# A change to a kernel

A Trainium2 kernel in Tile for eight cores. Each change is traced through the code before it is run; then its result is given, and at the end why.

## The inputs

The reference program's inputs, by name, type and shape, before any split over the cores:

~~~text
x: bfloat16 [64, 256, 128]
adj: bfloat16 [256, 256]
L0_gnn_w3_w: bfloat16 [128, 256]
L0_gnn_w3_b: bfloat16 [128]
L0_gnn_u3_w: bfloat16 [128, 128]
L0_gnn_u3_b: bfloat16 [128]
L0_gnn_w4_w: bfloat16 [128, 256]
L0_gnn_w4_b: bfloat16 [128]
L0_gnn_w5_w: bfloat16 [128, 256]
L0_gnn_w5_b: bfloat16 [128]
L0_gnn_u5_w: bfloat16 [128, 128]
L0_gnn_u5_b: bfloat16 [128]
L1_gnn_Theta1: bfloat16 [640, 128]
L1_gnn_bias: bfloat16 [128]
L2_gnn_weight: bfloat16 [128, 128]
L2_gnn_bias: bfloat16 [128]
L3_gnn_b_lin: bfloat16 [256]
L3_gnn_a: bfloat16 [256]
~~~

## The kernel

This version passes the check below. Parts that the changes do not touch are left out, as marked.

~~~python
import concourse.tile as tile
from concourse import mybir
AL = mybir.AluOpType
AF = mybir.ActivationFunctionType
BF = mybir.dt.bfloat16
F32 = mybir.dt.float32
I32 = mybir.dt.int32
AX = mybir.AxisListType
GROUPS = [[0],[1],[2],[3],[4,5],[6,7]]
class Buf:
    def __init__(self, kind, owner=None):
        self.kind, self.owner = kind, owner
        self.slot = self.t = None
        self.writers, self.readers, self.open = [], [], False
class Op:
    def __init__(self, eng, cost, fn, reads, writes, prio, after=()):
        self.eng, self.cost, self.fn, self.prio, self.mode = eng, cost, fn, prio, "full"
        self.bufs = list(dict.fromkeys(list(reads) + list(writes)))
        deps = list(after)
        for b in reads:
            deps += b.writers
        for b in writes:
            deps += b.writers + b.readers
        for b in reads:
            b.readers.append(self)
        for b in writes:
            b.writers.append(self)
        self.deps = list(dict.fromkeys(d for d in deps if d is not self))
        self.end = None
        self.group = int(prio) - 10 if 10.0 <= prio < 20.0 else None
class Ext:
    eng = "ext"
    def __init__(self, end):
        self.end = end
SLACK = 0.1
LAT = {"ext": 0.0, "PE": 0.2, "ACT": 0.17, "DVE": 0.16, "Pool": 0.17, "DMA": 1.1}
class Sched:
    def __init__(self):
        self.slots, self.free = {}, {}
        self.t = dict.fromkeys(["PE", "ACT", "DVE", "Pool", "DMA"], 0.0)
        self.pending, self.order, self.held = [], [], {}
        self.sources = []
        self.started = False
        self.crit = 10.0
        self.chain_slots, self.chaining = [], False
        self.mode = "full"
    def op(self, eng, cost, fn, reads=(), writes=(), prio=10.0, after=()):
        o = Op(eng, cost, fn, reads, writes, prio, after)
        self.pending.append(o)
        return o
    def can_alloc(self, b):
        n = len(self.free[b.kind])
        if b.kind == "P" and b.owner is not None:
            lead = b.owner == min((o.group for o in self.pending if o.group is not None), default=None)
            return n >= ((1 if lead else 2) if self.held.get(b.owner) else (2 if lead else 4))
        return n >= 1
    def ready(self, o):
        r = 0.0
        for d in o.deps:
            if d.end is None:
                return None
            r = max(r, d.end + (0.0 if d.eng == o.eng != "Pool" else LAT[d.eng] + (SLACK if self.started else 0.0)))
        for b in o.bufs:
            if b.slot is None:
                if not self.can_alloc(b):
                    return None
                r = max(r, min(self.free[b.kind])[0])
        return r
    def place(self, o, eng, start):
        for b in o.bufs:
            if b.slot is None:
                fr = self.free[b.kind]
                pick = min(fr)
# ... lines 74 to 84 left out
        self.t[eng] = o.end
        self.order.append(o)
        if o in self.pending:
            self.pending.remove(o)
        for b in o.bufs:
            self.maybe_release(b)
    def maybe_release(self, b):
        users = b.writers + b.readers
        if b.slot is None or b.open or any(u.end is None for u in users) or getattr(b, "done", False):
            return
        b.done = True
        when = max(u.end + LAT[u.eng] for u in users)
        if self.chaining and b.kind == "P" and b.slot >= 4:
            self.chain_slots.append(when)
        else:
            self.free[b.kind].append((when, b.slot))
        if b.kind == "P":
            self.held[b.owner] -= 1
    def run(self):
        while True:
            best = None
            for o in self.pending:
                r = self.ready(o)
                if r is None:
                    continue
                if isinstance(o.eng, tuple):
                    engs = o.eng[:1] if self.started else o.eng
                else:
                    engs = (o.eng,)
                eng = min(engs, key=lambda e: max(r, self.t[e]) + (o.cost[e] if isinstance(o.cost, dict) else o.cost)
                          + (0.4 if e == "ACT" and o.prio != self.crit and len(engs) > 1 else 0.0))
                s = max(r, self.t[eng])
                pr = o.prio
                if eng == "PE" and o.group is not None and self.started:
                    pr = 3.0 + 0.1 * o.group
                key = (round(s, 3), pr)
                if best is None or key < best[0]:
                    best = (key, o, eng, s)
            for src in self.sources:
                got = src(self)
                if got is not None:
                    s, eng, make = got
                    key = (round(s, 3), 4.0 if eng == "PE" else 1000.0)
                    if best is None or key < best[0]:
                        best = (key, make, eng, s)
            if best is None:
                break
            key, o, eng, s = best
            if not self.started and isinstance(o, Op) and o.prio != self.crit:
                c = o.cost[eng] if isinstance(o.cost, dict) else o.cost
                for q in self.pending:
                    if q.prio == self.crit and (q.eng == eng or (isinstance(q.eng, tuple) and q.eng[0] == eng)):
                        r = self.ready(q)
                        if r is not None and r < s + c - 0.1:
                            o, s = q, max(r, self.t[eng])
                            break
            if not isinstance(o, Op):
                o = o()
            self.place(o, eng, s)
        assert not self.pending, [(o.eng, o.prio) for o in self.pending[:10]]
    def emit(self):
        for o in self.order:
            if o.fn is not None:
                o.fn(o.eng)
def ca(n, ptr=0, src=61):
    return (src + n) / 1200 + 0.093 * ptr
def cd(n):
    return (66 + n) / 960
def cm(n):
    return n / 1950
def input_shard_spec():
    return {"x": (("core_a", "core_b", "hbm"), None, None)}
def kernel(tc, ins, outs):
    nc = tc.nc
    out = outs[0]
    NB = 8
    group_of = {b: (g, i) for g, bs in enumerate(GROUPS) for i, b in enumerate(bs)}
    S = Sched()
    with (
        tc.sbuf_pool(name="const", bufs=1) as cp,
        tc.sbuf_pool(name="state", bufs=1) as sp,
        tc.psum_pool(name="pp", bufs=1) as pp,
    ):
        for kind, n, cols, dt in [("R", 9, 4096, BF), ("A", 5, 2048, BF), ("T", 30, 512, BF), ("D", 2, 1024, BF), ("U", 4, 512, F32), ("C", 16, 8, F32), ("O", 8, 256, BF)]:
            S.slots[kind] = [sp.tile([128, cols], dt, name=f"{kind}{i}") for i in range(n)]
            S.free[kind] = [(0.0, i) for i in range(n)]
        S.slots["P"] = [pp.tile([128, 512], F32, name=f"bank{i}") for i in range(8)]
        chain = S.slots["P"][4:]
        S.free["P"] = [(0.0, i) for i in range(8)]
        every = [sp.tile([128, 8, 2, 128], BF, name=f"every{b}") for b in range(NB)]
        xv = ins["x"][:, :, :].rearrange("b (k p) d -> p b k d", p=128)
        arrive, n_load = {}, 0
        def load(key, dst, src, dur=0.2):
            nonlocal n_load
            nc.sync.dma_start(out=dst, in_=src)
            arrive[key] = Ext(max(2.3, 2.3 + 0.37 * n_load + dur))
            n_load += 1
        xN = [sp.tile([128, len(bs), 2, 128], BF, name=f"xN{g}") for g, bs in enumerate(GROUPS)]
        adjN = cp.tile([128, 2, 256], BF, name="adjN")
        adjE = cp.tile([128, 2, 256], BF, name="adjE")
        wraw = cp.tile([128, 8, 128], BF, name="wraw")
        bias_raw = cp.tile([128, 11], BF, name="bias_raw")
        theta = cp.tile([128, 5, 128], BF, name="theta")
        w2l = cp.tile([128, 128], BF, name="w2l")
        b2row = cp.tile([128, 128], BF, name="b2row")
        blrow = cp.tile([128, 256], BF, name="blrow")
        def load_x(g):
            load(f"x{g}", xN[g][:], xv[:, GROUPS[g][0]:GROUPS[g][-1] + 1])
        def load_w(nm):
            src = ins[f"L0_gnn_{nm}_w"][:, :]
            if nm[0] == "w":
                i = int(nm[1]) - 3
                load(nm, wraw[:, 2 * i:2 * i + 2, :], src.rearrange("o (s d) -> o s d", s=2))
            else:
                load(nm, wraw[:, 6 if nm == "u3" else 7, :], src)
        def load_b(i, nm):
            load(nm, bias_raw[:, i:i + 1], ins[nm][:].rearrange("(p o) -> p o", o=1))
        def row(ap, n):
            return ap.rearrange("(o d) -> o d", o=1).broadcast_to([128, n])
        load_x(0)
        load("adjN", adjN[:], ins["adj"][:, :].rearrange("(t p) w -> p t w", p=128))
        for nm in ["w4", "u3", "w3", "w5", "u5"]:
            load_w(nm)
        for i, nm in enumerate(["L0_gnn_w3_b", "L0_gnn_u3_b", "L0_gnn_w4_b", "L0_gnn_w5_b", "L0_gnn_u5_b"]):
            load_b(i, nm)
        for g in range(1, len(GROUPS)):
            load_x(g)
        load("theta", theta[:], ins["L1_gnn_Theta1"][:, :].rearrange("(s f) o -> f s o", f=128))
        load_b(5, "L1_gnn_bias")
        load_b(6, "L2_gnn_bias")
        load("w2l", w2l[:], ins["L2_gnn_weight"][:, :])
        load("b2row", b2row[:], row(ins["L2_gnn_bias"][:], 128))
        load("bl", bias_raw[:, 7:9], ins["L3_gnn_b_lin"][:].rearrange("(h p) -> p h", p=128))
        load("a", bias_raw[:, 9:11], ins["L3_gnn_a"][:].rearrange("(h p) -> p h", p=128))
        load("adjE", adjE[:], ins["adj"][:, :].rearrange("(p k) w -> p k w", k=2))
        load("blrow", blrow[:], row(ins["L3_gnn_b_lin"][:], 256))
        ident = cp.tile([128, 128], BF, name="ident")
        cent = cp.tile([128, 128], BF, name="cent")
        id125 = cp.tile([128, 128], BF, name="id125")
        idhalf = cp.tile([128, 128], BF, name="idhalf")
        meanm = cp.tile([128, 128], BF, name="meanm")
        onesm = cp.tile([128, 128], BF, name="onesm")
        halfm = cp.tile([128, 128], BF, name="halfm")
        mhalf = cp.tile([128, 4], F32, name="mhalf")
        def diag(t, base, fill):
            nc.gpsimd.memset(t[:], base)
            nc.gpsimd.affine_select(out=t[:], in_=t[:], compare_op=AL.not_equal, fill=fill,
                                    base=0, pattern=[[-1, 128]], channel_multiplier=1)
        diag(ident, 0.0, 1.0)
        diag(cent, -1.0 / 128, 1.0 - 1.0 / 128)
        nc.vector.memset(meanm[:], 1.0 / 128)
        nc.vector.memset(mhalf[:], -0.5)
        diag(idhalf, 0.0, 0.5)
        nidhalf = cp.tile([128, 128], BF, name="nidhalf")
        diag(nidhalf, 0.0, -0.5)
        diag(id125, 0.0, 1.25)
        nc.gpsimd.memset(onesm[:], 1.0)
        nc.gpsimd.memset(halfm[:], 0.5)
        SEL = cp.tile([128, 16, 2], BF, name="SEL")
        DEL = cp.tile([128, 16, 2], BF, name="DEL")
        for r in range(4):
            nc.gpsimd.tensor_copy(SEL[32 * r:32 * r + 32].rearrange("p m k -> p (m k)"), ident[32 * r:32 * r + 32, 32 * r:32 * r + 32])
        nc.gpsimd.tensor_copy(DEL[:, 0:1], SEL[:, 0:1])
        nc.gpsimd.tensor_tensor(DEL[:, 1:16], SEL[:, 1:16], SEL[:, 0:15], AL.subtract)
        bias = cp.tile([128, 11], F32, name="bias")
        bz = cp.tile([128, 3], F32, name="bz")
        nbl = cp.tile([128, 2], F32, name="nbl")
        b1 = bias[:, 5:6]
        b2 = bias[:, 6:7]
        Z = cp.tile([128, 2, 63], BF, name="Z")
        nc.gpsimd.memset(Z[:], 0.0)
        L = cp.tile([128, 2, 128], BF, name="L")
        nc.gpsimd.memset(L[:], 0.25)
        adjT = cp.tile([128, 2, 256], BF, name="adjT")
        wT = cp.tile([128, 5, 128], BF, name="wT")
        th = cp.tile([128, 3, 128], BF, name="th")
        tht = cp.tile([128, 128], F32, name="tht")
        consts = Ext(3.0)
        arr = lambda *k: [consts] + [arrive[x] for x in k]
        ready = {}
        def f_adjT(p):
            for s in range(2):
                for t in range(2):
                    nc.tensor.matmul(p.t[:, t * 256 + s * 128:t * 256 + (s + 1) * 128], adjN[:, s, t * 128:(t + 1) * 128], ident[:], start=True, stop=True, skip_group_check=True)
        def setup_adjT():
            p = Buf("P")
            S.op("PE", cm(512), lambda e: f_adjT(p), [], [p], 9.0, arr("adjN"))
            ready["adjT"] = [S.op("DVE", cd(512), lambda e: nc.vector.tensor_copy(adjT[:].rearrange("p t n -> p (t n)"), p.t[:]), [p], [], 9.0)]
        def setup_w(key, dst, parts):
            p = Buf("P")
            def fn(e):
                for i, (srcs, idm) in enumerate(parts):
                    for j, x in enumerate(srcs):
                        nc.tensor.matmul(p.t[:, i * 128:(i + 1) * 128], wraw[:, x, :], idm[:], start=j == 0, stop=j == len(srcs) - 1, skip_group_check=True)
            n = len(parts) * 128
            S.op("PE", cm(2 * n), fn, [], [p], 10.05, arr(*key))
            o = S.op("DVE", cd(n), lambda e: nc.vector.tensor_copy(dst, p.t[:, 0:n].rearrange("p (a b) -> p a b", b=128)), [p], [], 10.05)
            for k in key:
                ready[k] = [o]
        def f_bias0(e):
            nc.vector.tensor_copy(bias[:, 0:5], bias_raw[:, 0:5])
            nc.vector.tensor_tensor(bz[:, 0:1], bias[:, 0:1], bias[:, 1:2], AL.add)
            nc.vector.tensor_tensor(bz[:, 1:2], bias[:, 2:3], bias[:, 1:2], AL.add)
            nc.vector.tensor_tensor(bz[:, 2:3], bias[:, 3:4], bias[:, 4:5], AL.add)
            nc.vector.tensor_scalar(bz[:, 0:2], bz[:, 0:2], 0.5, None, AL.mult)
        def f_bias1(e):
            nc.vector.tensor_copy(bias[:, 5:11], bias_raw[:, 5:11])
            nc.vector.tensor_scalar(nbl[:], bias[:, 7:9], -1.0, None, AL.mult)
            for h in range(2):
                nc.vector.tensor_copy(Z[:, h, 31:32], bias_raw[:, 9 + h:10 + h])
                nc.vector.tensor_scalar(L[:, h, :], L[:, h, :], bias[:, 9 + h:10 + h], None, AL.mult)
        def f_th(e):
            nc.gpsimd.tensor_tensor(th[:, 1, :], theta[:, 1, :], theta[:, 3, :], AL.add)
            nc.gpsimd.tensor_tensor(tht[:], theta[:, 2, :], theta[:, 4, :], AL.add)
            nc.gpsimd.tensor_tensor(th[:, 0, :], theta[:, 0, :], tht[:], AL.subtract)
            nc.gpsimd.tensor_tensor(th[:, 2, :], tht[:], tht[:], AL.add)
        setup_adjT()
        setup_w(("w4", "u3"), wT[:, 1:4:2, :], [((2, 3), ident), ((6,), ident)])
        setup_w(("w3",), wT[:, 0:1, :], [((0, 1), ident)])
        setup_w(("w5", "u5"), wT[:, 2:5:2, :], [((4, 5), ident), ((7,), idhalf)])
        ready["bz"] = [S.op("DVE", 0.37, f_bias0, [], [], 10.05, arr("L0_gnn_w3_b", "L0_gnn_u3_b", "L0_gnn_w4_b", "L0_gnn_w5_b", "L0_gnn_u5_b"))]
        ready["bias"] = [S.op("DVE", 0.7, f_bias1, [], [], 10.06, arr("L1_gnn_bias", "L2_gnn_bias", "bl", "a"))]
        ready["th"] = [S.op("Pool", 1.55, f_th, [], [], 10.06, arr("theta"))]
        T_ = lambda: Buf("T")
        C_ = lambda: Buf("C")
        xF, h4T, h4N = {}, {}, {}
        def mmseq(ps, terms):
            for i, (lhsT, rhs) in enumerate(terms):
                nc.tensor.matmul(ps, lhsT, rhs, start=i == 0, stop=i == len(terms) - 1, skip_group_check=True)
        def front(g):
            GB = len(GROUPS[g])
            T, Q = GB * 256, GB * 2
            pr = 10.0 + g
            qs = [slice(q * 128, (q + 1) * 128) for q in range(Q)]
            P_ = lambda: Buf("P", owner=g)
            def nb(b, q):
                return b.t[:, q * 128:(q + 1) * 128]
            def pe(cols, fn, reads, dst, needs=()):
                S.op("PE", cm(cols), lambda e: fn(), reads, [dst], pr, [o for k in needs for o in ready.get(k) or [arrive[k]]])
            def gemm(terms, needs=()):
                p = P_()
                if g > 1:
                    pe(T * len(terms), lambda: mmseq(p.t[:, 0:T], [(w, x.t[:, 0:T]) for w, x in terms]), [x for _, x in terms], p, needs)
                    return p
                for i, (w, x) in enumerate(terms):
                    pe(T, lambda i=i, w=w, x=x: nc.tensor.matmul(p.t[:, 0:T], w, x.t[:, 0:T], start=i == 0, stop=i == len(terms) - 1, skip_group_check=True), [x], p, needs)
                return p
            def perq(terms, reads, p=None):
                p = p or P_()
                def fn():
                    for q in range(Q):
                        mmseq(p.t[:, qs[q]], [f(q) for f in terms])
                def one(i, f):
                    for q in range(Q):
                        lhsT, rhs = f(q)
                        nc.tensor.matmul(p.t[:, qs[q]], lhsT, rhs, start=i == 0 and q == 0, stop=i == len(terms) - 1, skip_group_check=True)
                if len(reads) == len(terms) and g <= 1:
                    for i, f in enumerate(terms):
                        pe(T, lambda i=i, f=f: one(i, f), [reads[i]], p)
                else:
                    pe(T * len(terms), fn, reads, p)
                return p
            def evac(p, dst=None, fast=True):
                dst = dst or T_()
                def fn(e):
                    (nc.scalar.copy if e == "ACT" else nc.vector.tensor_copy)(dst.t[:, 0:T], p.t[:, 0:T])
                S.op(("ACT", "DVE"), {"ACT": ca(T), "DVE": cd(T)}, fn, [p], [dst], pr)
                return dst
            def act(p, func, bias=None, scale=1.0, needs=()):
                dst = T_()
                kw = {} if bias is None else {"bias": bias}
                S.op("ACT", ca(T, bias is not None), lambda e: nc.scalar.activation(dst.t[:, 0:T], p.t[:, 0:T], func, scale=scale, **kw), [p], [dst], pr, [o for k in needs for o in ready[k]])
                return dst
            def tt(a, b, op, pool=False):
                dst = T_()
                eng = "Pool" if pool else "DVE"
                S.op(eng, 0.08 + T / 600 if pool else cd(T / 2), lambda e: (nc.gpsimd if pool else nc.vector).tensor_tensor(dst.t[:, 0:T], a.t[:, 0:T], b.t[:, 0:T], op), [a, b], [dst], pr)
                return dst
            def rsqrt(sq, col, fl, op, vp):
                def fn():
                    for q in range(Q):
                        nc.tensor.matmul(vp.t[:, q:q + 1], sq.t[:, qs[q]], col, start=True, stop=True, skip_group_check=True)
                pe(60 * Q, fn, [sq], vp)
                v, rs = C_(), C_()
                S.op("DVE", 0.075, lambda e: nc.vector.tensor_scalar(v.t[:, 0:Q], vp.t[:, 0:Q], fl, None, op), [vp], [v], pr)
                S.op("Pool", 0.32 + 0.165 * Q, lambda e: nc.gpsimd.tensor_tensor(rs.t[:, 0:Q], v.t[:, 0:Q], mhalf[:, 0:Q], AL.pow), [v], [rs], pr)
                return rs
            def q3(ap):
                return ap.rearrange("p (q d) -> p q d", d=128)
            def scaled(x, rs, func):
                dst = T_()
                op0, v = (AL.max, 0.0) if func == AF.Relu else (AL.mult, 1.0)
                def fn(e):
                    if e == "DVE":
                        nc.vector.scalar_tensor_tensor(q3(dst.t[:, 0:T]), q3(x.t[:, 0:T]), v, rs.t[:, 0:Q].unsqueeze(2).broadcast_to([128, Q, 128]), op0, AL.mult)
                        return
                    for q in range(Q):
                        nc.scalar.activation(nb(dst, q), x.t[:, qs[q]], func, scale=rs.t[:, q:q + 1])
                S.op(("ACT", "DVE"), {"ACT": Q * ca(128, 1), "DVE": cd(T)}, fn, [x, rs], [dst], pr)
                return dst
            def layernorm(xs):
                xc = gemm([(cent[:], x) for x in xs])
                sq = act(xc, AF.Square)
                xn = perq([lambda q, x=x: (x.t[:, qs[q]], cent[:]) for x in xs], xs)
                rs = rsqrt(sq, meanm[:, 0:1], 1e-5, AL.add, xc)
                dn = scaled(xn, rs, AF.Relu)
                p = perq([lambda q: (nb(dn, q), ident[:])], [dn])
                return evac(p), dn
            def agg(hN, A):
                p = P_()
                def fn():
                    for b in range(GB):
                        mmseq(p.t[:, b * 256:(b + 1) * 256], [(nb(hN, 2 * b + t), A[:, t, :]) for t in range(2)])
                pe(2 * T, fn, [hN], p, ["adjT"])
                return p
            p = P_()
            def xt():
                for q in range(Q):
                    nc.tensor.matmul(p.t[:, qs[q]], xN[g][:, q // 2, q % 2, :], ident[:], start=True, stop=True, skip_group_check=True)
            pe(T, xt, [], p, [f"x{g}"])
            xT = evac(p)
            hT, hN = layernorm([xT])
            for step in range(5):
                mT = evac(agg(hN, adjT))
                r = act(gemm([(wT[:, 3, :], hT), (wT[:, 1, :], mT)], ["w4"]), AF.Tanh, bz[:, 1:2], 0.5, ["bz"])
                z = act(gemm([(wT[:, 3, :], hT), (wT[:, 0, :], mT)], ["w3"]), AF.Tanh, bz[:, 0:1], 0.5)
                rh = tt(r, hT, AL.mult)
                hv = act(gemm([(wT[:, 2, :], mT), (wT[:, 4, :], hT), (wT[:, 4, :], rh)], ["w5"]), AF.Tanh, bz[:, 2:3])
                if g > 99:
                    parts = [hT, hv, tt(tt(hv, hT, AL.subtract), z, AL.mult)]
                    if step < 4:
                        hT = evac(gemm([(idhalf[:], x) for x in parts]))
                        hN = evac(perq([lambda q, x=hT: (nb(x, q), ident[:])], [hT]))
                    else:
                        xT = evac(gemm([(ident[:], xT)] + [(idhalf[:], x) for x in parts]))
                    continue
                zh = tt(z, hT, AL.mult, pool=g > 0)
                zv = tt(z, hv, AL.mult)
                parts = [(hT, idhalf), (zh, nidhalf), (hv, idhalf), (zv, idhalf)]
                if step < 4:
                    hN = evac(perq([lambda q, x=x, i=i: (x.t[:, qs[q]], i[:]) for x, i in parts], [x for x, _ in parts]))
                    hT = evac(gemm([(i[:], x) for x, i in parts]))
                else:
                    xT = evac(gemm([(ident[:], xT)] + [(i[:], x) for x, i in parts]))
            h, hn = layernorm([xT])
            m = agg(hn, adjN)
            m2 = P_()
            def nat_agg(hn=hn):
                for b in range(GB):
                    for k in range(2):
                        mmseq(m2.t[:, (2 * b + k) * 128:(2 * b + k + 1) * 128],
                              [(adjN[:, t, k * 128:(k + 1) * 128], nb(hn, 2 * b + t)) for t in range(2)])
            pe(2 * T, nat_agg, [hn], m2)
            x1n = evac(m2)
            x1 = evac(m)
            x2 = evac(agg(x1n, adjN))
            o1 = act(gemm([(th[:, 0, :], h), (th[:, 1, :], x1), (th[:, 2, :], x2)], ["th"]), AF.Relu, b1, needs=["bias"])
            h, hn = layernorm([xT, o1])
            y = evac(agg(hn, adjT))
            ps = gemm([(w2l[:], h), (w2l[:], y)], ["w2l", "b2row", "adjE", "blrow"])
            sq = act(ps, AF.Square, b2)
            yn = perq([lambda q: (meanm[:], b2row[:]), lambda q: (nb(h, q), w2l[:]), lambda q: (nb(y, q), w2l[:])], [h, y])
            rs = rsqrt(sq, onesm[:, 0:1], 1e-24, AL.max, ps)
            yb = scaled(yn, rs, AF.Identity)
            px = perq([lambda q, x=xT: (ident[:], nb(x, q)), lambda q: (ident[:], nb(o1, q)), lambda q: (nb(yb, q), ident[:])], [xT, o1, yb])
            xF[g] = evac(px)
            h4T[g], h4N[g] = layernorm([xF[g]])
            for b_ in (xF[g], h4T[g], h4N[g]):
                b_.open = True
        class Batch:
            def __init__(self, b):
                self.b, self.left, self.units, self.prepped, self.closed = b, 64, [], False, False
                self.g, self.bl = group_of[b]
                self.m_of, self.n_red = {}, 0
            def prep(self):
                g, bl = self.g, self.bl
                pr = 1.0 + self.b * 0.1
                ups, sp_ = Buf("P"), Buf("P")
                self.sp = sp_
                hT = h4T[g]
                def lin(dst, t):
                    hb = hT.t[:, bl * 256:(bl + 1) * 256]
                    for h in range(2):
                        nc.tensor.matmul(dst.t[:, h * 256:(h + 1) * 256], adjT[:, t, h * 128:(h + 1) * 128], hb, start=True, stop=True, skip_group_check=True)
                S.op("PE", cm(512), lambda e: lin(ups, 0), [hT], [ups], pr)
                S.op("PE", cm(512), lambda e: lin(sp_, 1), [hT], [sp_], pr)
                self.nu, self.sd, self.uN = Buf("T"), Buf("D"), Buf("T" if self.chain else "U")
                self.keep = (self.nu, self.sd, self.uN) + (() if self.chain else (sp_,))
                def uv(h):
                    return ups.t[:, h * 256:(h + 1) * 256].rearrange("p (g m k) -> p g m k", k=2, g=4)
                def f_nu(h, sign):
                    lo, hi = (0, 2 * self.split[h][0]) if sign > 0 else (2 * self.split[h][0], 32 - self.split[h][2])
                    if hi > lo:
                        nv = self.nuv(h).rearrange("p m g k -> p g m k")
                        nc.scalar.activation(nv[:, :, lo:hi], uv(h)[:, :, lo:hi], AF.Identity,
                                             bias=(bias[:, 7 + h:8 + h] if sign > 0 else nbl[:, h:h + 1]), scale=float(sign))
                def f_uf(h):
                    lo = 32 - self.split[h][2]
                    if lo < 32:
                        nc.scalar.activation(self.ufv(h)[:, :, lo:32], uv(h)[:, :, lo:32], AF.Identity, bias=bias[:, 7 + h:8 + h])
                for h in range(2):
                    S.op("ACT", 0.24, lambda e, h=h: f_nu(h, 1), [ups], [self.nu], pr)
                    S.op("ACT", 0.24, lambda e, h=h: f_nu(h, -1), [ups], [self.nu], pr)
                    S.op("ACT", ca(512), lambda e, h=h: nc.scalar.copy(
                        self.sdv(h), sp_.t[:, h * 256:(h + 1) * 256].unsqueeze(2).broadcast_to([128, 256, 2])), [sp_], [self.sd], pr)
                if self.chain:
                    up = Buf("P")
                    def f_un(e):
                        for t in range(2):
                            nc.tensor.matmul(up.t[:, t * 256:(t + 1) * 256], hT.t[:, bl * 256 + t * 128:bl * 256 + (t + 1) * 128], adjT[:, 0, :], start=True, stop=False, skip_group_check=True)
                            nc.tensor.matmul(up.t[:, t * 256:(t + 1) * 256], meanm[:], blrow[:], start=False, stop=True, skip_group_check=True)
                    S.op("PE", cm(1024), f_un, [hT], [up], pr)
                    S.op("ACT", ca(512), lambda e: nc.scalar.copy(self.uN.t[:], up.t[:]), [up], [self.uN], pr)
                else:
                    for h in range(2):
# ... lines 500 to 504 left out
                def einit():
                    Ef = self.E.t[:]
                    nc.tensor.matmul(Ef, id125[:], adjE[:].rearrange("p k j -> p j k"), start=True, stop=False, skip_group_check=True)
                    for h in range(2):
                        nc.tensor.matmul(Ef, L[:, h, :], self.sd.t[:, h * 512:(h + 1) * 512], start=False, stop=False, skip_group_check=True)
                S.op("PE", cm(1536), lambda e: einit(), [self.sd], [self.E], pr)
                self.prepped = True
            def nuv(self, h):
                return self.nu.t[:, h * 256:(h + 1) * 256].rearrange("p (m g k) -> p m g k", m=32, g=4)
            def ufv(self, h):
                return self.uN.t[:, h * 256:(h + 1) * 256].rearrange("p (g m k) -> p g m k", m=32, g=4)
            def sdv(self, h):
                return self.sd.t[:, h * 512:(h + 1) * 512].rearrange("p (j k) -> p j k", k=2)
            def reduce(self, h, m, R):
                self.n_red += 1
                for gg in range(4):
                    nc.tensor.matmul(self.E.t[32 * gg:32 * gg + 32, :], Z[:, h, 31 - m:63 - m], R[gg],
                                     start=False, stop=self.n_red == 64, skip_group_check=True, tile_position=(0, 32 * gg))
            def take(self, kind, n):
                u = (kind, len([k for k, _ in self.units if k == kind]))
                self.units.append(u)
                self.left -= n
                if self.left == 0:
                    for x in self.keep:
                        x.open = False
                        closing.append(x)
                    self.assign()
                    self.post()
                return u
            def assign(self):
                n = {k: len([1 for q, _ in self.units if q == k]) for k in ("dma", "dve", "act")}
                na = n["act"] // 2
                _, d, a = min((abs(2 * d - n["dma"]) + (8 * (na - a) if self.chain else abs(2 * a - na)), d, a) for d in range(n["dma"] + 1) for a in range(na + 1)
                              if 0 <= 16 - d - a <= n["dve"])
                self.split = [(d, 16 - d - a, 2 * a), (n["dma"] - d, n["dve"] - (16 - d - a), n["act"] - 2 * a)]
                pos = {"dma": [], "dve": [], "act": []}
                for h in range(2):
                    D, V, A = self.split[h]
                    pos["dma"].append([(h, 2 * i) for i in range(D)])
                    pos["dve"].append([(h, 2 * D + 2 * i) for i in range(V)])
                    pos["act"].append([(h, 2 * D + 2 * V + i) for i in range(A)])
                for k, (p0, p1) in pos.items():
                    for i, hm in enumerate(p0 + p1):
                        self.m_of[(k, i)] = hm
            def red2(self, u, R):
                for mm_ in range(2):
                    def fn(e, mm_=mm_):
                        h, m = self.m_of[u]
                        self.reduce(h, m + mm_, [R.t[:, (mm_ * 4 + gg) * 512:(mm_ * 4 + gg + 1) * 512] for gg in range(4)])
                    o = S.op("PE", 0.26, fn, [R], [], 5.0, after=self.E.writers[:1])
                    o.mode = "col"
                    o.bufs.append(self.E)
                    self.E.writers.append(o)
            def dma_unit(self):
                R = Buf("R")
                R.open = True
                u = ("dma", len([k for k, _ in self.units if k == "dma"]))
                def f_copy(e):
                    h, m = self.m_of[u]
                    nc.gpsimd.tensor_copy(R.t[:].bitcast(I32).rearrange("p (a j) -> p a j", a=8),
                                          self.nuv(h)[:, m:m + 2].rearrange("p m g k -> p (m g k)").bitcast(I32).unsqueeze(2).broadcast_to([128, 8, 256]))
                def f_dma(e):
                    h, m = self.m_of[u]
                    nc.gpsimd.dma_start(out=R.t[:].rearrange("p (a x) -> p a x", a=8),
                                        in_=self.sd.t[:, h * 512:(h + 1) * 512].unsqueeze(1).broadcast_to([128, 8, 512]), accum_op=AL.add)
                first = S.op("Pool", 1.83, f_copy, [self.nu], [R], 900.0)
                S.pending.remove(first)
                S.op("Pool", 0.9, f_dma, [], [R], 20.0)
                S.op("DMA", 2.91, None, [self.sd], [R], 20.0)
                rl = S.op("DVE", 1.14, lambda e: nc.vector.tensor_scalar(R.t[:], R.t[:], 0.0, None, AL.max), [], [R], 20.0)
                self.red2(u, R)
                R.open = False
                inflight.append(rl)
                self.take("dma", 2)
                return first
            def dve_unit(self):
                R = Buf("R")
                R.open = True
                u = ("dve", len([k for k, _ in self.units if k == "dve"]))
                def f(e):
                    h, m = self.m_of[u]
                    nc.vector.tensor_tensor(R.t[:].rearrange("p (a j k) -> p a j k", a=8, k=2), self.sdv(h).unsqueeze(1).broadcast_to([128, 8, 256, 2]),
                                            self.nuv(h)[:, m:m + 2].rearrange("p m g k -> p (m g) k").unsqueeze(2).broadcast_to([128, 8, 256, 2]), AL.max)
                first = S.op("DVE", 2.2, f, [self.nu, self.sd], [R], 900.0)
# ... lines 589 to 593 left out
            def ptr_unit(self):
                R = Buf("A")
                R.open = True
                u = ("act", len([k for k, _ in self.units if k == "act"]))
                def f(gg, k):
                    h, m = self.m_of[u]
                    nc.scalar.activation(R.t[:].rearrange("p (g j k) -> p g j k", g=4, k=2)[:, gg, :, k], self.sp.t[:, h * 256:(h + 1) * 256],
                                         AF.Relu, bias=self.ufv(h)[:, gg, m, k:k + 1])
                ops = [S.op("ACT", 0.36, lambda e, gg=gg, k=k: f(gg, k), [self.sp, self.uN], [R], 30.0) for gg in range(4) for k in range(2)]
                def fr(e):
                    h, m = self.m_of[u]
                    self.reduce(h, m, [R.t[:, gg * 512:(gg + 1) * 512] for gg in range(4)])
# ... lines 606 to 614 left out
            def act_unit(self):
                R = Buf("A")
# ... lines 617 to 620 left out
                def f_chain(half):
# ... lines 622 to 629 left out
                    W = SEL if begin else DEL
# ... lines 631 to 636 left out
                for half in range(2):
                    C = chain_buf[half]
# ... lines 639 to 646 left out
                def fr(e):
                    h, m = self.m_of[u]
                    self.reduce(h, m, [R.t[:, gg * 512:(gg + 1) * 512] for gg in range(4)])
# ... lines 650 to 658 left out
            def post(self):
# ... lines 660 to 663 left out
                O = Buf("O")
# ... lines 665 to 668 left out
                def f_send(e):
                    Ov = k2(O.t[:])
                    cc.remote_dma_broadcast_einops(every[b][:], Ov, remote_sem=cc.sems[b], repeat="R p k d -> S p R k d")
                    cc.wait_inc(cc.sems[b], 16, acquire=[every[b][:]])
                    ov = out[:, :, :].rearrange("(r b) (p k) d -> b p r (k d)", b=NB, k=2)
                    nc.sync.dma_start(out=ov[b], in_=every[b][:].rearrange("p r k d -> p r (k d)"))
# ... lines 675 to 677 left out
            def tail_whole(self, E, Ev, O):
                g, bl, pr = self.g, self.bl, 0.0
                mx, nmx, sm, rc = C_(), C_(), C_(), C_()
                S.op("DVE", 0.6, lambda e: nc.vector.tensor_reduce(mx.t[:, 0:2], E.t[:].rearrange("p (j k) -> p k j", k=2), AX.X, AL.max), [E], [mx], pr)
                S.op("DVE", 0.075, lambda e: nc.vector.tensor_scalar(nmx.t[:, 0:2], mx.t[:, 0:2], -0.8, None, AL.mult), [mx], [nmx], pr)
                P = Buf("T")
# ... lines 684 to 689 left out
                def f_pt(e):
                    for jb in range(2):
                        for k in range(2):
                            nc.tensor.matmul(ptp.t[:, (2 * jb + k) * 128:(2 * jb + k + 1) * 128], P.t[:, k * 256 + jb * 128:k * 256 + (jb + 1) * 128], idhalf[:],
                                             start=True, stop=True, skip_group_check=True)
                S.op("PE", cm(512), f_pt, [P], [ptp], pr)
                S.op("ACT", ca(512), lambda e: nc.scalar.copy(PT.t[:], ptp.t[:]), [ptp], [PT], pr)
                def f_o(e):
                    for k in range(2):
                        mmseq(opx.t[:, 256 + k * 128:256 + (k + 1) * 128], [
                            (xF[g].t[:, bl * 256:(bl + 1) * 256].rearrange("p (n k) -> p k n", k=2)[:, k], ident[:]), (meanm[:], halfm[:])])
                        mmseq(opx.t[:, k * 128:(k + 1) * 128], [
                            (PT.t[:, (2 * jb + k) * 128:(2 * jb + k + 1) * 128], h4N[g].t[:, (2 * bl + jb) * 128:(2 * bl + jb + 1) * 128]) for jb in range(2)])
# ... lines 703 to 707 left out
                S.op("DVE", 0.34, lambda e: nc.vector.scalar_tensor_tensor(O.t[:], tn.t[:, 0:256], 0.5, opx.t[:, 256:512], AL.mult, AL.add), [tn, opx], [O], pr)
            def tail_split(self, E, Ev, O):
# ... lines 710 to 712 left out
                def f_res(e, k):
                    mmseq(opx[k].t[:, 128:256], [(xF[g].t[:, bl * 256:(bl + 1) * 256].rearrange("p (n k) -> p k n", k=2)[:, k], ident[:]), (meanm[:], halfm[:])])
                def f_pt(e, k):
                    for jb in range(2):
                        nc.tensor.matmul(ptp[k].t[:, jb * 128:(jb + 1) * 128], P[k].t[:, jb * 128:(jb + 1) * 128], idhalf[:], start=True, stop=True, skip_group_check=True)
                def f_cp(e, k):
                    (nc.scalar.copy if e == "ACT" else nc.vector.tensor_copy)(PT[k].t[:, 0:256], ptp[k].t[:, 0:256])
                def f_o(e, k):
                    mmseq(opx[k].t[:, 0:128], [(PT[k].t[:, jb * 128:(jb + 1) * 128], h4N[g].t[:, (2 * bl + jb) * 128:(2 * bl + jb + 1) * 128]) for jb in range(2)])
                def f_exp(e, k):
                    nc.scalar.activation(P[k].t[:, 0:256], Ev()[:, :, k], AF.Exp, bias=nmx[k].t[:, 0:1], scale=0.8, accum_out=sm[k].t[:, 0:1])
                def f_tanh(e, k):
                    nc.scalar.activation(tn[k].t[:, 0:128], opx[k].t[:, 0:128], AF.Tanh, scale=rc[k].t[:, 0:1])
                def f_out(e, k):
                    nc.vector.scalar_tensor_tensor(O.t[:, k * 128:(k + 1) * 128], tn[k].t[:, 0:128], 0.5, opx[k].t[:, 128:256], AL.mult, AL.add)
                def each(eng, cost, fn, reads, writes):
                    for k in range(2):
                        S.op(eng(k) if callable(eng) else eng, cost, lambda e, k=k: fn(e, k), [x[k] if isinstance(x, list) else x for x in reads], [x[k] if isinstance(x, list) else x for x in writes], pr + 0.01 * k)
                for k in range(2):
                    S.op("DVE", 0.33, lambda e, k=k: nc.vector.tensor_reduce(mx[k].t[:, 0:1], Ev()[:, :, k], AX.X, AL.max), [E], [mx[k]], pr)
                    S.op("DVE", 0.07, lambda e, k=k: nc.vector.tensor_scalar(nmx[k].t[:, 0:1], mx[k].t[:, 0:1], -0.8, None, AL.mult), [mx[k]], [nmx[k]], pr)
# ... lines 734 to 749 left out
        def current(least=0):
            for B in batches:
                if B.left > least:
                    return B
            return None
        def next_prep(S):
            B = next((B for B in batches if not B.prepped), None)
# ... lines 757 to 769 left out
        def unit_source(eng):
            def src(S):
# ... lines 772 to 774 left out
                B = current(14 if eng == "Pool" else 0)
# ... lines 776 to 781 left out
                if eng == "PE":
# ... lines 783 to 788 left out
                    C = chain_buf[0]
# ... lines 790 to 808 left out
        def last_act(B):
            odd = len([1 for k, _ in B.units if k == "act"]) % 2
            return B.left < (1 if odd else 2)
        S.sources = [unit_source(e) for e in ("DVE", "ACT", "PE", "Pool")]
        S.batches = batches
        S.run()
        ET = mybir.EngineType
# ... lines 816 to 819 left out
~~~

## The check

Each version is built for the chip and then run in the instruction-level simulator with its race detector on. The run must end, and the outputs must be finite and agree with the reference within bounds. A version can fail by a data race, a semaphore race, a deadlock, NaN or inf, wrong values, a read of memory that it has not written, or a refusal by the build. The simulator fills memory that was never written with NaN and refuses most reads of bytes that still belong to an earlier tile. Tile gives a tile its slot at its first write; tiles of one tag take their slots in the order in which the code first writes them, while other ready work may be reordered; a deadlock over slots is found when the kernel is built. The race detector takes semaphore waits and drains, with what follows from them, as order. Queue order serves between TensorE's matmuls and transposes, except in the row-tile case below; on another engine it does not order a compute instruction's write after an earlier compute instruction's read, whatever the distance. It also counts as data races, when nothing orders them, two engines on one PSUM bank and 32-partition quadrant, reads included; two matmuls from different row tiles of one tiling mode into one bank and quadrant; and two Pool instructions in which different Q7 cores both read or both write the same 16 partitions, the cores being counted from each operand's start partition. A wait on an engine's compute instruction covers its earlier compute instructions. Most reads of SBUF or PSUM bytes last written under another tensor's name are refused, padding included.

## Change 1, to the kernel above

~~~diff
--- before.py
+++ after.py
@@ -7,6 +7,8 @@
 I32 = mybir.dt.int32
 AX = mybir.AxisListType
 GROUPS = [[0],[1],[2],[3],[4,5],[6,7]]
+FUSED = {0}
+STATS = {0}
 class Buf:
     def __init__(self, kind, owner=None):
         self.kind, self.owner = kind, owner
@@ -135,7 +137,7 @@
                 for q in self.pending:
                     if q.prio == self.crit and (q.eng == eng or (isinstance(q.eng, tuple) and q.eng[0] == eng)):
                         r = self.ready(q)
-                        if r is not None and r < s + c - 0.1:
+                        if r is not None and r < s + c - 0.2:
                             o, s = q, max(r, self.t[eng])
                             break
             if not isinstance(o, Op):
@@ -257,6 +259,7 @@
         nc.gpsimd.memset(L[:], 0.25)
         adjT = cp.tile([128, 2, 256], BF, name="adjT")
         wT = cp.tile([128, 5, 128], BF, name="wT")
+        wH = cp.tile([128, 4, 128], BF, name="wH")
         th = cp.tile([128, 3, 128], BF, name="th")
         tht = cp.tile([128, 128], F32, name="tht")
         consts = Ext(3.0)
@@ -304,6 +307,9 @@
         setup_w(("w5", "u5"), wT[:, 2:5:2, :], [((4, 5), ident), ((7,), idhalf)])
         ready["bz"] = [S.op("DVE", 0.37, f_bias0, [], [], 10.05, arr("L0_gnn_w3_b", "L0_gnn_u3_b", "L0_gnn_w4_b", "L0_gnn_w5_b", "L0_gnn_u5_b"))]
         ready["bias"] = [S.op("DVE", 0.7, f_bias1, [], [], 10.06, arr("L1_gnn_bias", "L2_gnn_bias", "bl", "a"))]
+        for i, k in enumerate(("w3", "w4", "w5", "u3")):
+            S.op("Pool", 0.3, lambda e, i=i: nc.gpsimd.tensor_scalar(wH[:, i, :], wT[:, i, :], 0.5, None, AL.mult), [], [], 10.05, ready[k])
+            ready[k] = [S.pending[-1]] + ready[k]
         ready["th"] = [S.op("Pool", 1.55, f_th, [], [], 10.06, arr("theta"))]
         T_ = lambda: Buf("T")
         C_ = lambda: Buf("C")
@@ -344,11 +350,11 @@
                 else:
                     pe(T * len(terms), fn, reads, p)
                 return p
-            def evac(p, dst=None, fast=True):
+            def evac(p, dst=None, n=T):
                 dst = dst or T_()
                 def fn(e):
-                    (nc.scalar.copy if e == "ACT" else nc.vector.tensor_copy)(dst.t[:, 0:T], p.t[:, 0:T])
-                S.op(("ACT", "DVE"), {"ACT": ca(T), "DVE": cd(T)}, fn, [p], [dst], pr)
+                    (nc.scalar.copy if e == "ACT" else nc.vector.tensor_copy)(dst.t[:, 0:n], p.t[:, 0:n])
+                S.op(("ACT", "DVE"), {"ACT": ca(n), "DVE": cd(n)}, fn, [p], [dst], pr)
                 return dst
             def act(p, func, bias=None, scale=1.0, needs=()):
                 dst = T_()
@@ -382,7 +388,22 @@
                         nc.scalar.activation(nb(dst, q), x.t[:, qs[q]], func, scale=rs.t[:, q:q + 1])
                 S.op(("ACT", "DVE"), {"ACT": Q * ca(128, 1), "DVE": cd(T)}, fn, [x, rs], [dst], pr)
                 return dst
+            def stats(x, scale, fl, op):
+                v, rs = C_(), C_()
+                for q in range(Q):
+                    dump = T_()
+                    S.op("ACT", ca(128) + 0.09, lambda e, q=q, dump=dump: nc.scalar.activation(
+                        dump.t[:, 0:128], x.t[:, qs[q]], AF.Square, scale=scale ** 0.5, accum_out=v.t[:, q:q + 1]), [x], [dump, v], pr)
+                def f_pow(e):
+                    nc.gpsimd.tensor_scalar(v.t[:, 0:Q], v.t[:, 0:Q], fl, None, op)
+                    nc.gpsimd.tensor_tensor(rs.t[:, 0:Q], v.t[:, 0:Q], mhalf[:, 0:Q], AL.pow)
+                S.op("Pool", 0.42 + 0.165 * Q, f_pow, [v], [rs], pr)
+                return rs
             def layernorm(xs):
+                if g in STATS:
+                    xn = perq([lambda q, x=x: (x.t[:, qs[q]], cent[:]) for x in xs], xs)
+                    dn = scaled(xn, stats(xn, 1.0 / 128, 1e-5, AL.add), AF.Relu)
+                    return evac(perq([lambda q: (nb(dn, q), ident[:])], [dn])), dn
                 xc = gemm([(cent[:], x) for x in xs])
                 sq = act(xc, AF.Square)
                 xn = perq([lambda q, x=x: (x.t[:, qs[q]], cent[:]) for x in xs], xs)
@@ -404,7 +425,50 @@
             pe(T, xt, [], p, [f"x{g}"])
             xT = evac(p)
             hT, hN = layernorm([xT])
-            for step in range(5):
+            parts, W, half = [hT], wT, ident
+            for step in range(5 if g in FUSED else 0):
+                pA, pB, pR = P_(), P_(), P_()
+                late = []
+                for i, x in enumerate(parts):
+                    st, sp_ = i == 0, i == len(parts) - 1
+                    def f_a(x=x, st=st, sp_=sp_, W=W, pA=pA):
+                        for q in range(2):
+                            nc.tensor.matmul(pA.t[:, qs[q]], x.t[:, qs[q]], W[:, 1, :], start=st and q == 0, stop=sp_, skip_group_check=True)
+                    def f_b(x=x, st=st, sp_=sp_, W=W, pB=pB):
+                        for q in range(2):
+                            nc.tensor.matmul(pB.t[:, q * 256:(q + 1) * 256].rearrange("p (w d) -> p w d", w=2), x.t[:, qs[q]], W[:, 0:3:2, :], start=st and q == 0, stop=sp_, skip_group_check=True)
+                    pe(T, f_a, [x], pA, ["w4", "w3", "w5"])
+                    pe(T, lambda x=x, st=st, u=W[:, 3, :], pR=pR: nc.tensor.matmul(pR.t[:, 0:T], u, x.t[:, 0:T], start=st, stop=False, skip_group_check=True), [x], pR)
+                    late.append(lambda x=x, f_b=f_b, pB=pB: pe(2 * T, f_b, [x], pB))
+                hA = evac(pA)
+                if step:
+                    hT = evac(gemm([(half[:], x) for x in parts]))
+                for f in late:
+                    f()
+                hB = evac(pB, n=512)
+                def gate(u, hW, off, step_, extra=(), hT=hT):
+                    p = pR if hW is hA else P_()
+                    if p is not pR:
+                        pe(T, lambda: nc.tensor.matmul(p.t[:, 0:T], wT[:, u, :], hT.t[:, 0:T], start=True, stop=False, skip_group_check=True), [hT], p)
+                    def f_agg():
+                        for t in range(2):
+                            o = t * step_ + off
+                            nc.tensor.matmul(p.t[:, 0:T], hW.t[:, o:o + 128], adjT[:, t, :], start=False, stop=not extra and t == 1, skip_group_check=True)
+                    pe(2 * T, f_agg, [hW], p, ["adjT"])
+                    for x in extra:
+                        pe(T, lambda: nc.tensor.matmul(p.t[:, 0:T], wT[:, u, :], x.t[:, 0:T], start=False, stop=True, skip_group_check=True), [x], p)
+                    return p
+                r = act(gate(3, hA, 0, 128), AF.Tanh, bz[:, 1:2], 0.5, ["bz"])
+                rh = tt(r, hT, AL.mult)
+                z = act(gate(3, hB, 0, 256), AF.Tanh, bz[:, 0:1], 0.5)
+                hv = act(gate(4, hB, 128, 256, [rh]), AF.Tanh, bz[:, 2:3])
+                a = tt(hT, tt(z, hT, AL.mult), AL.subtract)
+                c = T_()
+                S.op("DVE", cd(T), lambda e, c=c, z=z, hv=hv: nc.vector.scalar_tensor_tensor(c.t[:, 0:T], z.t[:, 0:T], 1.0, hv.t[:, 0:T], AL.add, AL.mult), [z, hv], [c], pr)
+                parts, W, half = [a, c], wH, idhalf
+            if g in FUSED:
+                xT = evac(gemm([(ident[:], xT)] + [(idhalf[:], x) for x in parts]))
+            for step in range(0 if g in FUSED else 5):
                 mT = evac(agg(hN, adjT))
                 r = act(gemm([(wT[:, 3, :], hT), (wT[:, 1, :], mT)], ["w4"]), AF.Tanh, bz[:, 1:2], 0.5, ["bz"])
                 z = act(gemm([(wT[:, 3, :], hT), (wT[:, 0, :], mT)], ["w3"]), AF.Tanh, bz[:, 0:1], 0.5)
@@ -422,12 +486,15 @@
                 zv = tt(z, hv, AL.mult)
                 parts = [(hT, idhalf), (zh, nidhalf), (hv, idhalf), (zv, idhalf)]
                 if step < 4:
-                    hN = evac(perq([lambda q, x=x, i=i: (x.t[:, qs[q]], i[:]) for x, i in parts], [x for x, _ in parts]))
-                    hT = evac(gemm([(i[:], x) for x, i in parts]))
+                    if g <= 1:
+                        hN = evac(perq([lambda q, x=x, i=i: (x.t[:, qs[q]], i[:]) for x, i in parts], [x for x, _ in parts]))
+                        hT = evac(perq([lambda q, x=hN: (nb(x, q), ident[:])], [hN]))
+                    else:
+                        hT = evac(gemm([(i[:], x) for x, i in parts]))
+                        hN = evac(perq([lambda q, x=hT: (nb(x, q), ident[:])], [hT]))
                 else:
                     xT = evac(gemm([(ident[:], xT)] + [(i[:], x) for x, i in parts]))
             h, hn = layernorm([xT])
-            m = agg(hn, adjN)
             m2 = P_()
             def nat_agg(hn=hn):
                 for b in range(GB):
@@ -436,15 +503,17 @@
                               [(adjN[:, t, k * 128:(k + 1) * 128], nb(hn, 2 * b + t)) for t in range(2)])
             pe(2 * T, nat_agg, [hn], m2)
             x1n = evac(m2)
-            x1 = evac(m)
+            x1 = evac(perq([lambda q, x=x1n: (nb(x, q), ident[:])], [x1n]))
             x2 = evac(agg(x1n, adjN))
             o1 = act(gemm([(th[:, 0, :], h), (th[:, 1, :], x1), (th[:, 2, :], x2)], ["th"]), AF.Relu, b1, needs=["bias"])
             h, hn = layernorm([xT, o1])
             y = evac(agg(hn, adjT))
-            ps = gemm([(w2l[:], h), (w2l[:], y)], ["w2l", "b2row", "adjE", "blrow"])
-            sq = act(ps, AF.Square, b2)
             yn = perq([lambda q: (meanm[:], b2row[:]), lambda q: (nb(h, q), w2l[:]), lambda q: (nb(y, q), w2l[:])], [h, y])
-            rs = rsqrt(sq, onesm[:, 0:1], 1e-24, AL.max, ps)
+            if g in STATS:
+                rs = stats(yn, 1.0, 1e-24, AL.max)
+            else:
+                ps = gemm([(w2l[:], h), (w2l[:], y)])
+                rs = rsqrt(act(ps, AF.Square, b2), onesm[:, 0:1], 1e-24, AL.max, ps)
             yb = scaled(yn, rs, AF.Identity)
             px = perq([lambda q, x=xT: (ident[:], nb(x, q)), lambda q: (ident[:], nb(o1, q)), lambda q: (nb(yb, q), ident[:])], [xT, o1, yb])
             xF[g] = evac(px)
~~~

### Trace

1. The hunks in order.
   - `FUSED = {0}`, `STATS = {0}`: new constants.
   - The swap threshold goes from 0.1 to 0.2: list order only.
   - New tile `wH` [128, 4, 128] bf16, 1 KiB per partition, and four Pool ops that write it from `wT`; `ready[k]` gets each one in front.
   - `evac` takes `n` in place of `fast`.
   - New `stats`, with `T` dumps, two `C` slots, ACT `accum_out` and two Pool instructions; `layernorm` uses it for group 0.
   - A fused five-step loop for group 0, with banks `pA`, `pB`, `pR`, two gate banks and a gemm bank.
   - The old loop runs for the other groups; the `hT`/`hN` order splits on `g <= 1`.
   - `m = agg(hn, adjN)` goes; `x1` becomes a transpose of `x1n`.
   - `yn` moves ahead of `ps`; the needs on `w2l`, `b2row`, `adjE`, `blrow` go.

2. Threshold. The swap picks another op `q` only if `self.ready(q)` is not None, so its dependencies already have an `end`. Any order it makes still respects `deps`. For the reads whose writers `deps` name, correctness is untouched.

3. `wH`: contents and writers. Keys are enumerated as w3, w4, w5, u3 for i = 0..3. `wT` slots: `wT[:, 1:4:2]` receives w4 at 1 and u3 at 3; `wT[:, 0:1]` receives w3; `wT[:, 2:5:2]` receives w5 at 2 and half of u5 at 4. The indices match. Each Pool op has `ready[k]`, the DVE copy, as `after`, so it is emitted behind its source. `S.pending[-1]` is the op just appended. Operands are SBUF bf16, legal for GpSimd.

4. Does any matmul read `wT` or `wH` before it is written? The `pe` for `pR` reads `W[:, 3, :]` with no needs, and the hv gate's first matmul reads `wT[:, 4, :]` with none. `emit` follows `order`, so a premature placement would read unwritten bytes. Estimated times decide. w4 and u3 arrive by 2.3 + 0.37*3 + 0.2 = 3.61, with the copy near 4.4; u5 by 4.72, with its copy near 5.6. Group 0's `hT` needs x0 at 2.5, a transpose, an evacuation, the centring, two ACT stats of about 0.25, a Pool op of 0.75, a scaling, a transpose and an evacuation, giving about 6.3. Both reads depend on `hT`, so they come after the copies. The `wH[:, 3]` op goes on Pool near 5; its first reader is step 1, which needs `a` from step 0, several microseconds later. The gap is a matter of the estimates but is wide.

5. `bz` for `z`, which carries no needs. The five biases arrive by 2.3 + 0.37*11 + 0.2 = 6.57, so `bz` ends near 6.94. `z` comes behind `pB`, the `hB` evacuation and an aggregation, near 8. It is placed later than `f_bias0`.

6. PSUM flags in the fused loop. `f_a` writes columns 0-127 with start, then 128-255 without. On the PSUM page of the Trainium skill a start clears the bits of the whole bank over the written quadrants, so q=1 finds clear bits and overwrites. Part two adds. `f_b`: q=0 writes 0-255 as [128, 2, 128] against `W[:, 0:3:2, :]`, also [128, 2, 128]; q=1 writes 256-511. 512 fp32 is exactly one bank. `pR`: part 0 starts, later parts and `f_agg` accumulate. Between tensors each `Buf` has its own bank tile; `b.writers` keeps the order of ops in one bank. Is a second group opened in any of these banks before the first ends? No: each bank holds one chain.

7. The algebra. The old update is 0.5*(h - zh + hv + zv). New: `a` = h - z*h, `c` = (z + 1)*hv, and the state is 0.5*(a + c). `W, half = wH, idhalf` applies the half once to `pA`, `pB`, `pR` and `hT`. The gates other than r use full `wT` on the full `hT`, remade when `step` is nonzero. r: u3 h plus the aggregation of `hA`, which holds h by w4 at stride 128. z takes `off` 0 in stride 256, the w3 half; hv takes 128, the w5 half, with `wT[:, 4]` on `hT` and on `rh`. These match the old terms; biases and scales are unchanged. At the end `xT` adds `idhalf` times both parts. Middle step 2 has the same form as step 1.

8. Closures. `emit` runs after the loops, so late binding could shift names. `f_a`, `f_b` and the `pR` lambda bind x, st, W and bank as defaults. `late` binds `f_b` and `pB`. In `gate`, `p`, `hW`, `off`, `u`, `extra` are locals of one call and `hT` a default; the lambda over `x` in `extra` sees a list of one. `c`, `z`, `hv` are defaults. Every name resolves as intended.

9. `stats`. The scale becomes sqrt(1/128), so the sum of Square gives the mean square of centred `xn`. For `yn` the scale is 1 and the b2 row is already in via `meanm` times `b2row`; the floor is `max` 1e-24 as before. `accum_out` goes to a [128, 1] fp32 column, the form `f_exp` uses. `f_pow` writes `v` in place and reads it next on Pool; Tile tracks this read-after-write and adds the wait, and each core stays on its own partitions. `dump` is written in 128 columns and never read. The ACT read of the bank and the later `scaled` read are ordered through `rs`.

10. The other groups. For g = 1 `hT` is the transpose of `hN`; for g > 1 `hN` is the transpose of `hT`, with x bound. `x1`: `nat_agg` gives adjN-transposed times h in node order; its per-block transpose equals the old `agg(hn, adjN)`. `nat_agg` itself does not name "adjT" and reads `adjN`, a DMA load issued before `emit`.

11. The removed needs. `w2l`, `b2row`, `adjE`, `blrow` are loaded by `nc.sync.dma_start` while the program is being written, ahead of every emitted op; Tile orders the reads behind them. The needs were time estimates only. `b2` stays behind `ready["bias"]` through `o1`.

12. Can the list scheduler run out of banks and trip `assert not self.pending`? A non-leading group needs two free banks to take one, so one stays for the leader. Group 0 may hold `pR` and both gates while `pB` waits; `r` needs only `hA`, so `pR` is freed, and the leader may take a single free bank for `pB`. That wait ends. Part of `src`, `place` and `next_prep` is left out, so the full interplay with the units cannot be followed; no cycle shows. `T` slots: the two dumps free themselves when done.

13. Space: growth of 1 KiB; the printed tiles sum to about 192,000 bytes against roughly 208 KiB usable.

14. Weighing. No fault was met on the printed lines. The riskiest new access is the `pR` matmul's read of `W[:, 3, :]` without needs; it is closed by its dependence on `hT`, or on `a`, placed well after the copy or the Pool op. What remains is unseen scheduler interplay, which would show as a build assertion. The forecast is that the version should pass.

Verdict before the run: it passes the check (chance of passing: 83 in 100).

### Result

The version passed the check.

## Why change 1 passed

A near version read memory that it had not written, or went out of bounds:

~~~text
concourse.bass_interp.WorkerFailure: Worker process crashed during simulation: 1 (exit code 1), 2 (exit code 1), 3 (exit code 1), 4 (exit code 1), 5 (exit code 1), 6 (exit code 1), 7 (exit code 1), 8 (exit code 1)
Worker 1 raised RuntimeError: Attempt to read data for psum tensor bank0_177 (id: 1) accessed memory that's partially uninitialized
(The other workers' errors are in this exception's `raised`, and on stderr.)
~~~

From that version to this one:

~~~diff
--- before.py
+++ after.py
@@ -432,13 +432,13 @@
                 for i, x in enumerate(parts):
                     st, sp_ = i == 0, i == len(parts) - 1
-                    def f_a(x=x, st=st, sp_=sp_, W=W):
+                    def f_a(x=x, st=st, sp_=sp_, W=W, pA=pA):
                         for q in range(2):
                             nc.tensor.matmul(pA.t[:, qs[q]], x.t[:, qs[q]], W[:, 1, :], start=st and q == 0, stop=sp_, skip_group_check=True)
-                    def f_b(x=x, st=st, sp_=sp_, W=W):
+                    def f_b(x=x, st=st, sp_=sp_, W=W, pB=pB):
                         for q in range(2):
                             nc.tensor.matmul(pB.t[:, q * 256:(q + 1) * 256].rearrange("p (w d) -> p w d", w=2), x.t[:, qs[q]], W[:, 0:3:2, :], start=st and q == 0, stop=sp_, skip_group_check=True)
                     pe(T, f_a, [x], pA, ["w4", "w3", "w5"])
-                    pe(T, lambda x=x, st=st, u=W[:, 3, :]: nc.tensor.matmul(pR.t[:, 0:T], u, x.t[:, 0:T], start=st, stop=False, skip_group_check=True), [x], pR)
-                    late.append(lambda x=x, f_b=f_b: pe(2 * T, f_b, [x], pB))
+                    pe(T, lambda x=x, st=st, u=W[:, 3, :], pR=pR: nc.tensor.matmul(pR.t[:, 0:T], u, x.t[:, 0:T], start=st, stop=False, skip_group_check=True), [x], pR)
+                    late.append(lambda x=x, f_b=f_b, pB=pB: pe(2 * T, f_b, [x], pB))
                 hA = evac(pA)
                 if step:
@@ -487,5 +487,5 @@
                 parts = [(hT, idhalf), (zh, nidhalf), (hv, idhalf), (zv, idhalf)]
                 if step < 4:
-                    if True:
+                    if g <= 1:
                         hN = evac(perq([lambda q, x=x, i=i: (x.t[:, qs[q]], i[:]) for x, i in parts], [x for x, _ in parts]))
                         hT = evac(perq([lambda q, x=hN: (nb(x, q), ident[:])], [hN]))
~~~

The easiest break was deferred execution. `S.op` only records closures; `emit` calls `o.fn(o.eng)` after `front` has traced all five steps, and the fused loop rebinds `pA, pB, pR = P_(), P_(), P_()` at each step. A closure that looks the bank up by name would then use the last step's `Buf`, while the op's `writes` list still names its own step's bank. The defaults `pA=pA`, `pB=pB` and `pR=pR` fix the bank when the closure is made, so the matmuls write the bank that `evac(pA)`, `evac(pB, n=512)` and the gates read. That rule comes from the code and from Python's closures.

The near version lacks those defaults in `f_a`, `f_b`, the `pR` lambda and the `late` lambda; the last is called within its own step, so only the first three could reach a wrong bank. Its message, a read of "partially uninitialized" `bank0_177`, fits a step whose matmuls went to another bank while its reader went to the intended one. The message names no instruction, so the exact reader is likely an evacuation or a gate activation. The near version also has `if True:` for `if g <= 1:`; that only picks which of `hN` and `hT` is summed from `parts` and which is its transpose, both written before use, and does not explain unwritten PSUM.

On a chip. No chip run of this version is shown, and a pass in the simulator leaves that open.

The trace in hindsight. The forecast was right. Step 8 decided it: it saw that `emit` runs after the loops and named the defaults on x, st, W and the bank. Step 6 is false in "each holds one chain": `f_a` and `f_b` each build two, for q = 0 and 1, in disjoint columns; only q = 0 of the first part starts, so the sums stay right. Step 12 is false in "a non-leading group needs two free banks to take one": `can_alloc` asks 2 only if the group already holds a bank, and 4 otherwise. Nor does one stay for the leader: a `Buf("P")` without an owner, as in the setup and in `prep`, needs only one free bank. Steps 4 and 5 rested on estimated times, and step 12 on left-out scheduler lines; the pass settles those doubts for this build. The printed-tile sum in step 13 comes without its addends.

To carry over. When a change adds a loop whose closures run only at a later `emit`, check that every name rebound per trip that a closure reads, destination banks included, is bound as a default or is a local of one call, and that it matches the buffer in the op's dependency list.
